# A change to a kernel

A Trainium2 kernel in Tile for eight cores. Each change is traced through the code before it is run; then its result is given, and at the end why.

## The inputs

From the reference program:

~~~python
kernel_name = 'mk_xattn_ffn_d1_seqx_r8_d9a661'
~~~

The reference program's inputs, by name, type and shape, before any split over the cores:

~~~text
x: bfloat16 [2, 512, 128]
ctx_1024: bfloat16 [2, 32, 128]
L0_xattn_Wq: bfloat16 [128, 128]
L0_xattn_Wk: bfloat16 [128, 128]
L0_xattn_Wv: bfloat16 [128, 128]
L0_xattn_Wo: bfloat16 [128, 128]
L0_xattn_bo: bfloat16 [128]
L0_ffn_centroids: bfloat16 [8, 128]
L0_ffn_gamma: bfloat16 [8, 128]
L0_ffn_beta: bfloat16 [8, 128]
L0_ffn_W1: bfloat16 [8, 512, 128]
L0_ffn_b1: bfloat16 [8, 512]
L0_ffn_W2: bfloat16 [8, 128, 512]
L0_ffn_b2: bfloat16 [8, 128]
~~~

## The kernel

This version passes the check below.

~~~python
import numpy as np
import ml_dtypes
from concourse import mybir
import concourse.bass as bass
BF = mybir.dt.bfloat16
F32 = mybir.dt.float32
U32 = mybir.dt.uint32
AF = mybir.ActivationFunctionType
ALU = mybir.AluOpType
AX = mybir.AxisListType
EPS = 1e-5
SCALE = float(np.float32(1.0) / np.sqrt(np.float32(8.0)))
NEG = -1e30
def input_shard_spec():
    return {
        "x": ("core_a", ("core_b", "hbm"), None),
        "ctx_1024": ("core_a", None, None),
    }
def kernel(tc, ins, outs):
    nc = tc.nc
    with tc.tile_pool(name="sb", bufs=1) as sb, \
         tc.tile_pool(name="wk", bufs=3) as wk, \
         tc.tile_pool(name="ps", bufs=1, space=bass.MemoryType.PSUM) as ps:
        with tc.manual_schedule():
            _body(tc, nc, ins, outs[0], sb, wk, ps)
def _body(tc, nc, ins, out, sb, wk, ps):
    def T(shape, dt=BF, name=None):
        return sb.tile(shape, dt, name=name)
    def tp(shape, dt=BF, name=None):
        return ps.tile(shape, dt, name=name, tag="t", bufs=2)
    def hp(shape, dt=F32, name=None):
        return ps.tile(shape, dt, name=name, tag="h", bufs=3)
    V, A, P, PE = nc.vector, nc.scalar, nc.gpsimd, nc.tensor
    ones = T([128, 128], name="ones")
    V.memset(ones[:], 1.0)
    ctx = T([128, 128], name="ctx")
    V.memset(ctx[:], 0.0)
    sm = T([128, 128], name="sm")
    V.memset(sm[:], 0.0)
    zer = T([128, 128], name="zer")
    V.memset(zer[:], 0.0)
    b2p = T([128, 128], name="b2p")
    V.memset(b2p[:], 0.0)
    b1p = T([128, 512], name="b1p")
    V.memset(b1p[:], 0.0)
    b2q = T([128, 128], name="b2q")
    V.memset(b2q[:], 0.0)
    aug = T([128, 128], name="aug")
    V.memset(aug[:], 0.0)
    V.memset(aug[:, 0:1], 1.0)
    IC = T([128, 265], name="IC")
    V.memset(IC[:, 264:265], -1.0 / 128)
    cst = T([128, 3], F32, name="cst")
    V.memset(cst[:, 0:1], EPS)
    V.memset(cst[:, 1:2], float(np.log(SCALE)))
    V.memset(cst[:, 2:3], EPS * EPS)
    iota = T([128, 8], F32, name="iota")
    for e in range(8):
        V.memset(iota[:, e:e + 1], float(e))
    b1x = T([128, 3, 512], name="b1x")
    V.memset(b1x[:], 0.0)
    for i in range(3):
        V.memset(b1x[32 * i + 32:32 * i + 33, i, :], NEG)
    wq_n = T([128, 128], name="wq_n")
    nc.sync.dma_start(out=wq_n[:], in_=ins["L0_xattn_Wq"][:])
    wk_n = T([128, 128], name="wk_n")
    A.dma_start(out=wk_n[:], in_=ins["L0_xattn_Wk"][:])
    A.preload_act_table_set("natural_log_exp_and_others")
    xs = T([128, 128], name="xs")
    nc.sync.dma_start(out=xs[:], in_=ins["x"][0])
    pidt = T([128, 1], U32, name="pidt")
    nc.sync.dma_start(out=pidt[:], in_=nc.partition_id_tensor[:].broadcast_to([128, 1]))
    wv_n = T([128, 128], name="wv_n")
    nc.sync.dma_start(out=wv_n[:], in_=ins["L0_xattn_Wv"][:])
    nc.sync.dma_start(out=sm[0:8], in_=ins["L0_ffn_centroids"][:])
    nc.sync.dma_start(out=sm[8:16], in_=ins["L0_ffn_gamma"][:])
    nc.sync.dma_start(out=sm[16:24], in_=ins["L0_ffn_beta"][:])
    nc.sync.dma_start(out=sm[24:25], in_=ins["L0_xattn_bo"][:].unsqueeze(0))
    w1T = []
    for i in range(4):
        w = T([128, 1024], name=f"w1T{i}")
        nc.sync.dma_start_transpose(
            out=w[:].unsqueeze(1), in_=ins["L0_ffn_W1"][2 * i:2 * i + 2].rearrange("e f d -> (e f) d"))
        w1T.append(w)
    w2T = []
    for i in range(2):
        w = T([128, 4, 512], name=f"w2T{i}")
        nc.sync.dma_start_transpose(
            out=w[:], in_=ins["L0_ffn_W2"][4 * i:4 * i + 4].rearrange("e d f -> (e d) f"))
        w2T.append(w)
    P.dma_start(out=ctx[0:32], in_=ins["ctx_1024"][0])
    ident = T([128, 128], name="ident")
    P.affine_select(out=ident[:], in_=ones[:], pattern=[[-1, 128]], base=0, channel_multiplier=1,
                    compare_op=ALU.is_equal, fill=0.0)
    wo_n = T([128, 128], name="wo_n")
    P.dma_start(out=wo_n[:], in_=ins["L0_xattn_Wo"][:])
    kmg = T([128, 2, 8], name="kmg")
    P.affine_select(out=kmg[:], in_=ones[:, 0:16].rearrange("p (g h) -> p g h", h=8),
                    pattern=[[-64, 2], [-8, 8]], base=0, channel_multiplier=1,
                    compare_op=ALU.is_ge, fill=0.0)
    P.affine_select(out=kmg[:], in_=kmg[:], pattern=[[64, 2], [8, 8]], base=7, channel_multiplier=-1,
                    compare_op=ALU.is_ge, fill=0.0)
    R = T([128, 256], name="R")
    P.affine_select(out=R[:].rearrange("p (h k) -> p h k", k=32),
                    in_=ones[:, 0:32].unsqueeze(1).broadcast_to([128, 8, 32]),
                    pattern=[[0, 8], [-1, 32]], base=0, channel_multiplier=1,
                    compare_op=ALU.is_equal, fill=0.0)
    M0 = T([128, 128], name="M0")
    P.affine_select(out=M0[:], in_=zer[:], pattern=[[1, 128]], base=0, channel_multiplier=-1,
                    compare_op=ALU.is_ge, fill=NEG)
    bm = T([128, 4, 8], name="bm")
    P.affine_select(out=bm[:], in_=ones[:, 0:32].rearrange("p (g h) -> p g h", h=8),
                    pattern=[[-32, 4], [0, 8]], base=0, channel_multiplier=1,
                    compare_op=ALU.is_ge, fill=0.0)
    P.affine_select(out=bm[:], in_=bm[:], pattern=[[32, 4], [0, 8]], base=31, channel_multiplier=-1,
                    compare_op=ALU.is_ge, fill=0.0)
    bmf = bm[:].rearrange("p g e -> p (g e)")
    P.tensor_copy(IC[:, 0:128], ident[:])
    P.tensor_scalar_add(IC[:, 128:256], ident[:], -1.0 / 128)
    P.dma_start(out=b2p[0:5], in_=ins["L0_ffn_b2"][0:5])
    P.dma_start(out=b1p[0:5], in_=ins["L0_ffn_b1"][0:5])
    sel = T([128, 5, 128], name="sel")
    P.affine_select(out=sel[:], in_=ones[:].unsqueeze(1).broadcast_to([128, 5, 128]),
                    pattern=[[-1, 5], [0, 128]], base=0, channel_multiplier=1,
                    compare_op=ALU.is_equal, fill=0.0)
    P.dma_start(out=b1x[0:1], in_=ins["L0_ffn_b1"][5:8].unsqueeze(0))
    P.dma_start(out=b2q[33:98:32], in_=ins["L0_ffn_b2"][5:8])
    dum = ps.tile([128, 128], F32, name="dum", tag="y", bufs=2)
    def warm(n):
        for _ in range(n):
            PE.matmul(dum[:], lhsT=ones[:], rhs=ones[:], start=True, stop=True)
    warm(21)
    pk = tp([128, 256], name="pk")
    PE.transpose(pk[:, 0:128], wk_n[:], ident[:])
    wsum = T([128, 1], F32, name="wsum")
    V.reduce_sum(wsum[:], wq_n[:], axis=AX.X)
    wqc = T([128, 128], name="wqc")
    V.scalar_tensor_tensor(wqc[:], wsum[:].broadcast_to([128, 128]), -1.0 / 128, wq_n[:], op0=ALU.mult, op1=ALU.add)
    kmr = T([128, 8], F32, name="kmr")
    V.tensor_reduce(kmr[:], kmg[:].rearrange("p g h -> p h g"), axis=AX.X, op=ALU.add)
    pq = tp([128, 128], BF, name="pq")
    PE.transpose(pq[:], wqc[:], ident[:])
    pc = hp([128, 128], BF, name="pc")
    PE.transpose(pc[:], ctx[:], ident[:])
    px = hp([128, 128], BF, name="px")
    PE.transpose(px[:], xs[:], ident[:])
    wkT = T([128, 128], name="wkT")
    A.copy(wkT[:], pk[:, 0:128])
    ctxT = T([128, 4, 32], name="ctxT")
    A.copy(ctxT[:], pc[:, 0:32].unsqueeze(1).broadcast_to([128, 4, 32]))
    wqT = T([128, 128], name="wqT")
    V.tensor_copy(wqT[:], pq[:])
    pa = T([128, 1], U32, name="pa")
    V.tensor_scalar(pa[:], pidt[:], 3, None, op0=ALU.bitwise_and)
    xT = T([128, 128], name="xT")
    V.tensor_copy(xT[:], px[:])
    msk = T([128, 128], name="msk")
    V.scalar_tensor_tensor(msk[:], pa[:].broadcast_to([128, 128]), 0.0, M0[:], op0=ALU.is_equal, op1=ALU.mult)
    warm(3)
    pkt = hp([128, 32], name="pkt")
    PE.matmul(pkt[:], lhsT=wkT[:], rhs=ctxT[:, 0, :], start=True, stop=True)
    pqt = tp([128, 128], F32, name="pqt")
    PE.matmul(pqt[:], lhsT=wqT[:], rhs=xT[:], start=True, stop=True)
    warm(1)
    kbd = T([128, 8, 32], name="kbd")
    V.tensor_tensor(
        kbd[:], pkt[:].unsqueeze(1).broadcast_to([128, 8, 32]),
        kmr[:].unsqueeze(2).broadcast_to([128, 8, 32]), op=ALU.mult)
    kbdf = kbd[:].rearrange("p h k -> p (h k)")
    qT = T([128, 128], name="qT")
    A.copy(qT[:], pqt[:])
    st = T([128, 6], F32, name="st")
    mv = T([128, 2], F32, name="mv")
    V.bn_stats(st[:], xs[:])
    V.bn_aggr(mv[:], st[:])
    lv = T([128, 1], F32, name="lv")
    A.activation(lv[:], mv[:, 1:2], AF.Ln, bias=cst[:, 0:1])
    rs = T([128, 1], F32, name="rs")
    A.activation(rs[:], lv[:], AF.Exp, scale=-0.5, bias=cst[:, 1:2])
    sc = [hp([128, 256], name=f"sc{j}") for j in range(2)]
    for j in range(2):
        PE.matmul(sc[j][:], lhsT=msk[:], rhs=R[:], start=True, stop=False, skip_group_check=True)
    for j in range(2):
        r = slice(64 * j, 64 * j + 64)
        PE.matmul(sc[j][:], lhsT=qT[r, :], rhs=kbdf[r, :], start=False, stop=True, skip_group_check=True)
    psm = tp([128, 128], BF, name="psm")
    PE.transpose(psm[:], sm[:], ident[:])
    pv = tp([128, 128], name="pv")
    PE.transpose(pv[:], wv_n[:], ident[:])
    A.copy(IC[:, 256:264], psm[:, 0:8])
    wvT = T([128, 128], name="wvT")
    A.copy(wvT[:], pv[:])
    boB = T([128, 128], name="boB")
    A.copy(boB[:], psm[:, 24:25].broadcast_to([128, 128]))
    gT = T([128, 16], F32, name="gT")
    A.copy(gT[:], psm[:, 8:24])
    warm(4)
    nm = T([128, 16], F32, name="nm")
    sd = T([128, 16, 32], F32, name="sd")
    pr = T([128, 16, 32], name="pr")
    for j in range(2):
        V.tensor_reduce(nm[:, 8 * j:8 * j + 8], sc[j][:].rearrange("p (h k) -> p h k", k=32), axis=AX.X, op=ALU.max)
    for j in range(2):
        V.tensor_tensor(sd[:, 8 * j:8 * j + 8, :], sc[j][:].rearrange("p (h k) -> p h k", k=32),
                        nm[:, 8 * j:8 * j + 8].unsqueeze(2).broadcast_to([128, 8, 32]), op=ALU.subtract)
    pvr = tp([128, 4, 32], F32, name="pvr")
    PE.matmul(pvr[:], lhsT=ctxT[:].rearrange("p a b -> p (a b)"), rhs=wvT[:], start=True, stop=True)
    vx = T([128, 4, 32], name="vx")
    V.tensor_tensor(vx[:], pvr[:], bmf.unsqueeze(1).broadcast_to([128, 4, 32]), op=ALU.mult)
    pwo = tp([128, 265], F32, name="pwo")
    PE.matmul(pwo[:], lhsT=wo_n[:], rhs=IC[:], start=True, stop=True)
    for j in range(2):
        A.activation(pr[:, 8 * j:8 * j + 8, :], sd[:, 8 * j:8 * j + 8, :], AF.Exp, scale=rs[:])
    warm(8)
    prf = pr[:].rearrange("p h k -> p (h k)")
    pT = T([128, 4, 128], name="pT")
    den = T([128, 16], F32, name="den")
    pps = []
    def ptr(g, pp):
        PE.transpose(pp, prf[:, g * 128:(g + 1) * 128], ident[:])
    pp0 = hp([128, 2, 128], BF, name="pp0")
    ptr(0, pp0[:, 0, :])
    ptr(1, pp0[:, 1, :])
    V.reduce_sum(den[:, 0:8], pr[:, 0:8, :], axis=AX.X)
    x2 = ps.tile([128, 256], F32, name="x2", tag="x2")
    PE.matmul(x2[:], lhsT=xT[:], rhs=IC[:, 0:256], start=True, stop=False)
    PE.matmul(x2[:], lhsT=boB[:], rhs=IC[:, 0:256], start=False, stop=False)
    pc8 = tp([128, 8], F32, name="pc8")
    PE.matmul(pc8[:], lhsT=ones[:], rhs=IC[:, 256:264], start=True, stop=True)
    V.reduce_sum(den[:, 8:16], pr[:, 8:16, :], axis=AX.X)
    pp2 = hp([128, 128], BF, name="pp2")
    ptr(2, pp2[:])
    pp3 = hp([128, 128], BF, name="pp3")
    ptr(3, pp3[:])
    A.copy(pT[:, 0:2, :], pp0[:])
    pT2 = T([128, 128], name="pT2")
    V.tensor_copy(pT2[:], pp2[:])
    pT3 = T([128, 128], name="pT3")
    A.copy(pT3[:], pp3[:])
    rec = T([128, 16], F32, name="rec")
    V.reciprocal(rec[:], den[:])
    WW = T([128, 265], name="WW")
    A.copy(WW[:], pwo[:])
    csum = T([128, 8], F32, name="csum")
    A.copy(csum[:], pc8[:])
    warm(3)
    yn = T([128, 128], name="yn")
    def attn_out(i, lhs):
        py = tp([128, 2, 32], F32, name=f"py{i}")
        for g in range(2):
            PE.matmul(py[:, g, :], lhsT=lhs[g], rhs=vx[:, 2 * i + g, :], start=True, stop=True)
        V.tensor_tensor(
            yn[:, 64 * i:64 * i + 64].rearrange("p (h e) -> p h e", e=8),
            py[:].rearrange("p g (h e) -> p (g h) e", e=8),
            rec[:, 8 * i:8 * i + 8].unsqueeze(2).broadcast_to([128, 8, 8]), op=ALU.mult)
    attn_out(0, [pT[:, 0, :], pT[:, 1, :]])
    attn_out(1, [pT2[:], pT3[:]])
    xr = hp([128, 9], F32, name="xr")
    PE.matmul(xr[:], lhsT=xT[:], rhs=IC[:, 256:265], start=True, stop=False)
    PE.matmul(xr[:], lhsT=boB[:], rhs=IC[:, 256:265], start=False, stop=False)
    ys = [ps.tile([128, 3, 128], F32, name=f"y{j}", tag="y", bufs=2) for j in range(2)]
    def yslot(e):
        return ys[e % 2][:, e // 2, :]
    def yinit(e):
        PE.matmul(yslot(e), lhsT=sel[:, e, :], rhs=b2p[:], start=(e < 2), stop=False, skip_group_check=True)
    for e in range(3):
        yinit(e)
    pyt = tp([128, 128], name="pyt")
    PE.transpose(pyt[:], yn[:], ident[:])
    yT = T([128, 128], name="yT")
    V.tensor_copy(yT[:], pyt[:])
    for e in range(3, 5):
        yinit(e)
    PE.matmul(x2[:], lhsT=yT[:], rhs=WW[:, 0:256], start=False, stop=True)
    PE.matmul(xr[:], lhsT=yT[:], rhs=WW[:, 256:265], start=False, stop=True)
    hs = {}
    def bias(e):
        h = hp([128, 4, 128], name=f"h{e}") if e % 5 < 3 else tp([128, 4, 128], F32, name=f"h{e}")
        hs[e] = h
        for c in range(4):
            PE.matmul(h[:, c, :], lhsT=b1p[:, c * 128:(c + 1) * 128], rhs=sel[:, e, :],
                      start=(c == 0), stop=False, skip_group_check=True)
    sq = T([128, 128], name="sq")
    ss = T([128, 1], F32, name="ss")
    A.activation(sq[:], x2[:, 128:256], AF.Square, accum_out=ss[:])
    lv2 = T([128, 2], F32, name="lv2")
    r2 = T([128, 2], F32, name="r2")
    A.activation(lv2[:, 1:2], ss[:], AF.Ln, scale=(1.0 + EPS) / 128, bias=cst[:, 2:3])
    A.activation(r2[:, 1:2], lv2[:, 1:2], AF.Exp, scale=-0.5)
    z = T([128, 128], name="z")
    A.activation(z[:], x2[:, 128:256], AF.Copy, scale=r2[:, 1:2])
    A.activation(lv2[:, 0:1], ss[:], AF.Ln, scale=1.0 / 128, bias=cst[:, 0:1])
    A.activation(r2[:, 0:1], lv2[:, 0:1], AF.Exp, scale=-0.5)
    nmu = T([128, 1], F32, name="nmu")
    V.tensor_copy(nmu[:], xr[:, 8:9])
    S = T([128, 8], F32, name="S")
    V.scalar_tensor_tensor(S[:], csum[:], nmu[:], xr[:, 0:8], op0=ALU.mult, op1=ALU.add)
    mx = T([128, 8], F32, name="mx")
    V.max(mx[:], S[:])
    ix = T([128, 8], U32, name="ix")
    V.max_index(ix[:], mx[:], S[:])
    ixf = T([128, 1], F32, name="ixf")
    V.tensor_copy(ixf[:], ix[:, 0:1])
    V.tensor_scalar(aug[:, 32:128:32], iota[:, 5:8], ixf[:], None, op0=ALU.not_equal)
    V.tensor_scalar(aug[:, 33:128:32], iota[:, 5:8], ixf[:], None, op0=ALU.is_equal)
    for e in range(2):
        bias(e)
    dum2 = tp([128, 128], F32, name="dum2")
    for _ in range(6):
        PE.matmul(dum2[:], lhsT=ones[:], rhs=ones[:], start=True, stop=True)
    bias(2)
    pz = tp([128, 128], name="pz")
    PE.transpose(pz[:], z[:], ident[:])
    pau = tp([128, 128], name="pau")
    PE.transpose(pau[:], aug[:], ident[:])
    zT = T([128, 128], name="zT")
    zTe = {e: T([128, 128], name=f"zT{e}") for e in range(8)}
    def affine(e, eng, src):
        eng.tensor_scalar(zTe[e][:], src, gT[:, e:e + 1], gT[:, 8 + e:9 + e], op0=ALU.mult, op1=ALU.add)
    affine(0, V, pz[:])
    V.tensor_copy(zT[:], pz[:])
    affine(1, V, zT[:])
    affine(2, V, zT[:])
    bias(3)
    augT = T([128, 128], name="augT")
    V.tensor_copy(augT[:], pau[:])
    for e in range(3, 8):
        affine(e, P, zT[:])
    us = T([128, 1], F32, name="us")
    V.tensor_scalar(us[:], mx[:, 0:1], r2[:, 0:1], -80.0, op0=ALU.mult, op1=ALU.max)
    ue = T([128, 1], F32, name="ue")
    al = T([128, 1], F32, name="al")
    gate = T([128, 5], F32, name="gate")
    xk = T([128, 128], F32, name="xk")
    A.copy(xk[:], x2[:, 0:128])
    acc = T([128, 128], F32, name="acc")
    res = T([128, 128], name="res")
    def relu(eng, dst, src):
        if eng is A:
            A.activation(dst, src, AF.Relu)
        else:
            V.tensor_scalar_max(dst, src, 0.0)
    def up(e):
        h = hs[e]
        for c in range(4):
            o = (e % 2) * 512 + c * 128
            PE.matmul(h[:, c, :], lhsT=w1T[e // 2][:, o:o + 128], rhs=zTe[e][:], start=False, stop=(c == 3),
                      skip_group_check=True)
        a = wk.tile([128, 4, 128], BF, name=f"a{e}", tag="a", bufs=5)
        relu(V if e == 5 else A, a[:], h[:])
        return [a[:, c, :] for c in range(4)]
    def biasm(e):
        h = hp([128, 4, 128], name=f"h{e}")
        hs[e] = h
        for c in range(4):
            PE.matmul(h[:, c, :], lhsT=b1x[:, e - 5, c * 128:(c + 1) * 128], rhs=augT[:],
                      start=(c == 0), stop=False, skip_group_check=True)
    def down(e, a):
        dst = yslot(e) if e < 5 else ym[:]
        for c in range(4):
            PE.matmul(dst, lhsT=a[c], rhs=w2T[e // 4][:, c, (e % 4) * 128:(e % 4 + 1) * 128],
                      start=False, stop=(c == 3 and e not in (5, 6)), skip_group_check=True)
    aa = {}
    aa[0] = up(0)
    A.activation(ue[:], us[:], AF.Exp, scale=-1.0)
    aa[1] = up(1)
    bias(4)
    aa[2] = up(2)
    V.scalar_tensor_tensor(acc[:], x2[:, 128:256], r2[:, 0:1], xk[:], op0=ALU.mult, op1=ALU.add)
    V.tensor_scalar_add(ue[:], ue[:], 1.0)
    aa[3] = up(3)
    V.reciprocal(al[:], ue[:])
    V.tensor_scalar(gate[:], iota[:, 0:5], ixf[:], al[:], op0=ALU.is_equal, op1=ALU.mult)
    ym = ps.tile([128, 128], F32, name="ym", tag="x2")
    for e in range(8):
        down(e, aa[e])
        if e < 5:
            V.scalar_tensor_tensor(acc[:], yslot(e), gate[:, e:e + 1], acc[:], op0=ALU.mult, op1=ALU.add)
        if e + 5 < 8:
            biasm(e + 5)
        if e + 4 < 8:
            aa[e + 4] = up(e + 4)
        if e == 3:
            PE.matmul(ym[:], lhsT=augT[:], rhs=b2q[:], start=True, stop=False, skip_group_check=True)
    V.scalar_tensor_tensor(res[:], ym[:], al[:], acc[:], op0=ALU.mult, op1=ALU.add)
    every = T([128, 8, 128], name="every")
    with tc.collective(replica_groups=[list(range(8))], shared_outs=[every[:]], sems=1) as cc:
        (recv,) = cc.sems
        cc.remote_dma_broadcast_einops(every[:], res[:], remote_sem=recv, repeat="R p f -> S p R f")
        cc.wait_inc(recv, 16, acquire=[every[:]])
    nc.sync.dma_start(out=out.rearrange("b (r p) f -> p (b r) f", p=128), in_=every[:])
~~~

## The check

Each version is built for the chip and then run in the instruction-level simulator with its race detector on. The run must end, and the outputs must be finite and agree with the reference within bounds. A version can fail by a data race, a semaphore race, a deadlock, NaN or inf, wrong values, a read of memory that it has not written, or a refusal by the build. The simulator fills memory that was never written with NaN and refuses most reads of bytes that still belong to an earlier tile. Tile gives a tile its slot at its first write; tiles of one tag take their slots in the order in which the code first writes them, while other ready work may be reordered; a deadlock over slots is found when the kernel is built.

## Change 1, to the kernel above

~~~diff
--- before.py
+++ after.py
@@ -58,9 +58,6 @@
     for e in range(8):
         V.memset(iota[:, e:e + 1], float(e))
     b1x = T([128, 3, 512], name="b1x")
-    V.memset(b1x[:], 0.0)
-    for i in range(3):
-        V.memset(b1x[32 * i + 32:32 * i + 33, i, :], NEG)
     wq_n = T([128, 128], name="wq_n")
     nc.sync.dma_start(out=wq_n[:], in_=ins["L0_xattn_Wq"][:])
     wk_n = T([128, 128], name="wk_n")
@@ -123,6 +120,9 @@
     P.affine_select(out=sel[:], in_=ones[:].unsqueeze(1).broadcast_to([128, 5, 128]),
                     pattern=[[-1, 5], [0, 128]], base=0, channel_multiplier=1,
                     compare_op=ALU.is_equal, fill=0.0)
+    P.memset(b1x[:], 0.0)
+    for i in range(3):
+        P.memset(b1x[32 * i + 32:32 * i + 33, i, :], NEG)
     P.dma_start(out=b1x[0:1], in_=ins["L0_ffn_b1"][5:8].unsqueeze(0))
     P.dma_start(out=b2q[33:98:32], in_=ins["L0_ffn_b2"][5:8])
     dum = ps.tile([128, 128], F32, name="dum", tag="y", bufs=2)
@@ -255,9 +255,12 @@
             rec[:, 8 * i:8 * i + 8].unsqueeze(2).broadcast_to([128, 8, 8]), op=ALU.mult)
     attn_out(0, [pT[:, 0, :], pT[:, 1, :]])
     attn_out(1, [pT2[:], pT3[:]])
-    xr = hp([128, 9], F32, name="xr")
-    PE.matmul(xr[:], lhsT=xT[:], rhs=IC[:, 256:265], start=True, stop=False)
-    PE.matmul(xr[:], lhsT=boB[:], rhs=IC[:, 256:265], start=False, stop=False)
+    xrz = tp([128, 320], F32, name="xrz")
+    xr = xrz[:, 0:9]
+    pz = xrz[:, 128:192].bitcast(BF)
+    pau = xrz[:, 256:320].bitcast(BF)
+    PE.matmul(xr, lhsT=xT[:], rhs=IC[:, 256:265], start=True, stop=False)
+    PE.matmul(xr, lhsT=boB[:], rhs=IC[:, 256:265], start=False, stop=False)
     ys = [ps.tile([128, 3, 128], F32, name=f"y{j}", tag="y", bufs=2) for j in range(2)]
     def yslot(e):
         return ys[e % 2][:, e // 2, :]
@@ -272,7 +275,7 @@
     for e in range(3, 5):
         yinit(e)
     PE.matmul(x2[:], lhsT=yT[:], rhs=WW[:, 0:256], start=False, stop=True)
-    PE.matmul(xr[:], lhsT=yT[:], rhs=WW[:, 256:265], start=False, stop=True)
+    PE.matmul(xr, lhsT=yT[:], rhs=WW[:, 256:265], start=False, stop=True)
     hs = {}
     def bias(e):
         h = hp([128, 4, 128], name=f"h{e}") if e % 5 < 3 else tp([128, 4, 128], F32, name=f"h{e}")
@@ -292,9 +295,9 @@
     A.activation(lv2[:, 0:1], ss[:], AF.Ln, scale=1.0 / 128, bias=cst[:, 0:1])
     A.activation(r2[:, 0:1], lv2[:, 0:1], AF.Exp, scale=-0.5)
     nmu = T([128, 1], F32, name="nmu")
-    V.tensor_copy(nmu[:], xr[:, 8:9])
+    V.tensor_copy(nmu[:], xrz[:, 8:9])
     S = T([128, 8], F32, name="S")
-    V.scalar_tensor_tensor(S[:], csum[:], nmu[:], xr[:, 0:8], op0=ALU.mult, op1=ALU.add)
+    V.scalar_tensor_tensor(S[:], csum[:], nmu[:], xrz[:, 0:8], op0=ALU.mult, op1=ALU.add)
     mx = T([128, 8], F32, name="mx")
     V.max(mx[:], S[:])
     ix = T([128, 8], U32, name="ix")
@@ -303,27 +306,18 @@
     V.tensor_copy(ixf[:], ix[:, 0:1])
     V.tensor_scalar(aug[:, 32:128:32], iota[:, 5:8], ixf[:], None, op0=ALU.not_equal)
     V.tensor_scalar(aug[:, 33:128:32], iota[:, 5:8], ixf[:], None, op0=ALU.is_equal)
-    for e in range(2):
+    for e in range(4):
         bias(e)
-    dum2 = tp([128, 128], F32, name="dum2")
-    for _ in range(6):
-        PE.matmul(dum2[:], lhsT=ones[:], rhs=ones[:], start=True, stop=True)
-    bias(2)
-    pz = tp([128, 128], name="pz")
-    PE.transpose(pz[:], z[:], ident[:])
-    pau = tp([128, 128], name="pau")
-    PE.transpose(pau[:], aug[:], ident[:])
+    PE.transpose(pz, z[:], ident[:])
     zT = T([128, 128], name="zT")
     zTe = {e: T([128, 128], name=f"zT{e}") for e in range(8)}
     def affine(e, eng, src):
         eng.tensor_scalar(zTe[e][:], src, gT[:, e:e + 1], gT[:, 8 + e:9 + e], op0=ALU.mult, op1=ALU.add)
-    affine(0, V, pz[:])
-    V.tensor_copy(zT[:], pz[:])
+    affine(0, V, pz)
+    V.tensor_copy(zT[:], pz)
     affine(1, V, zT[:])
     affine(2, V, zT[:])
-    bias(3)
     augT = T([128, 128], name="augT")
-    V.tensor_copy(augT[:], pau[:])
     for e in range(3, 8):
         affine(e, P, zT[:])
     us = T([128, 1], F32, name="us")
@@ -363,9 +357,11 @@
     aa = {}
     aa[0] = up(0)
     A.activation(ue[:], us[:], AF.Exp, scale=-1.0)
+    PE.transpose(pau, aug[:], ident[:])
+    V.tensor_copy(augT[:], pau)
     aa[1] = up(1)
+    aa[2] = up(2)
     bias(4)
-    aa[2] = up(2)
     V.scalar_tensor_tensor(acc[:], x2[:, 128:256], r2[:, 0:1], xk[:], op0=ALU.mult, op1=ALU.add)
     V.tensor_scalar_add(ue[:], ue[:], 1.0)
     aa[3] = up(3)
~~~

### Trace

1. The diff, hunk by hunk.
 - Hunk 1 removes the VectorE memsets of `b1x` (zero fill and three NEG rows).
 - Hunk 2 adds the same four memsets on GpSimd, before the DMA into `b1x[0:1]`.
 - Hunk 3 replaces `xr` (tag "h") by `xrz`, [128, 320] F32, tag "t". It has views `xr` 0:9, `pz` 128:192 as BF and `pau` 256:320 as BF.
 - Hunk 4 renames the final xr matmul's output.
 - Hunk 5 makes `nmu` and `S` read `xrz`.
 - Hunk 6 issues `bias(0..3)` together, drops `dum2` and its six matmuls, drops the separate `pz`/`pau` tiles, and removes the early `pau` transpose and `augT` copy.
 - Hunk 7 puts the `pau` transpose and `augT` copy after `up(0)`, and `bias(4)` after `up(2)`.

2. Writers of `b1x`. Is each byte written before `biasm` reads it, with the values in the right order? `P.memset(b1x[:], 0.0)` covers 128 x 3 x 512 bf16. The loop writes partition 32 in slice 0, 64 in slice 1 and 96 in slice 2. `P.dma_start(out=b1x[0:1], ...)` then overwrites row 0. The tile is in SBUF, so GpSimd may write it. The fill and the NEG rows hit the same partitions, and each Q7 core owns its own 16 partitions, so no core reads or overwrites another's share. The DMA after the memset is an overlapping write on one tracked tile, which gets a semaphore. The first reader is `biasm(5)`, on TensorE, through the same tile. Values and order are those of the old text.

3. Geometry of `xrz`. 320 x 4 = 1280 bytes per partition, below the 2048-byte bank. `xr` takes bytes 0 to 35. `pz` starts at 128 x 4 = 512, and its 64 fp32 words read as 128 bf16 end at 768. `pau` takes 1024 to 1280. Nothing overlaps, and both starts are 4-byte aligned. The transposes write unit-step, even-length bf16 rows, the form in which the Trainium skill's PSUM page says each element lands at its own address. The output dtype equals the dtype of `z`, `aug` and `ident`, all BF. Shapes are [128, 128] on both sides.

4. Does a transpose in this bank destroy the `xr` sum? The page says such a transpose clears the bank's bits and overwrites its own outputs. The `xr` group is start=True, a second matmul, then `PE.matmul(xr, lhsT=yT[:], rhs=WW[:, 256:265], start=False, stop=True)`. That last one is issued on PE before `bias(0)` and `PE.transpose(pz, ...)`, and PE matmuls complete in program order. The group is closed when bits are cleared, and clearing leaves data in place. Between start and stop of `xr`, the other PE writes go to `ys`, `pyt` and `x2`, which are other tiles and so other banks.

5. Bank conflict: could V read `xrz[:, 0:9]` while PE writes `pz`? The columns are disjoint, so a byte-level tracker would give no edge. Tile's tracker for PSUM serialises any two engines on one bank within a tensor, and both views belong to `xrz`. So `pz` waits for the `S` operation, and `pau` waits for `affine(0, V, pz)` and `V.tensor_copy(zT[:], pz)`. Later affines read `zT` in SBUF. The VectorE chain from `S` to `aug` needs nothing after `pz` on PE, so those added edges form no cycle.

6. Slots of tag "h", three. The order is now ..., pp0, pp2, pp3, h0, h1, h2, h5, h6, h7. h0 to h2 need pp0, pp2 and pp3 released, by the `pT`, `pT2` and `pT3` copies, all before `attn_out` in the text and dependent on nothing later. h5 is written after `down(0)`, with h0 released by the ScalarE relu of `up(0)`. h6 and h7 follow h1 and h2 likewise.

7. Slots of tag "t", two. The order is ..., py0, py1, xrz, pyt, h3, h4. py0 and py1 are freed by the `yn` multiplies. xrz takes one slot, call it a, and pyt the other, b. xrz lives until `V.tensor_copy(augT[:], pau)`. h3 is first written by `bias(3)`, on PE ahead of both `pz` and `pau`. Would h3 need slot a, and so wait on a transpose behind it? pyt's last reader is the `yT` copy, which precedes even the yT matmuls. The allocator hands out slots from a free pool, so h3 takes b. A strictly rotating allocator would give a and a cycle, but allocation is from whatever is free, so this closes.

8. h4, with xrz in a and h3 in b. h3 stays until the relu of `up(3)`, after `bias(4)`, so h4 must get a. Its release needs the `pau` transpose, which PE issues between `up(0)` and `up(1)`, and the V copy. V has before that copy only `us`, the affines and earlier work; `us` needs `mx` and `r2`. `bias(4)` sits after `up(2)`, later on PE than `pau`. No cycle. `up(3)` then reads h3, which `bias(3)` filled.

9. Does a moved copy of `augT` stay ahead of its readers? They are `biasm(5..7)` and the `ym` matmul with `b2q`, all in the final loop, after the copy. `aug` columns 32/33, 64/65 and 96/97 are set before the transpose, column 0 and the zeros at the start.

10. Other queues. ScalarE does relu 0, then the `ue` Exp, then relu 1 and 2. `us` is on V ahead of the `augT` copy, so Exp does not hang on it. `acc` reads x2 and `xk` after `augT`, and `ym` still follows x2's last reader in the order of tag "x2". `yinit` and `down` sequences are untouched. Dropping `dum2` removes only throwaway matmuls; nothing reads it.

11. Weighing. The riskiest new access is `bias(3)` taking a "t" slot while `xrz` is held across it. The line that closes it is `V.tensor_copy(yT[:], pyt[:])`, which frees the other slot beforehand. Second is the shared bank of `xr`, `pz` and `pau`, closed by the per-bank serialisation and by the stop=True matmul issued before the transposes. No fault certain on every schedule was found. The forecast is a pass, with a slot deadlock as the residual risk.

Verdict before the run: it passes the check (chance of passing: 77 in 100).

### Result

The version passed the check.

## Why change 1 passed

A near version read memory that it had not written, or went out of bounds:

~~~text
concourse.bass_interp.WorkerFailure: Worker process crashed during simulation: 1 (exit code 1), 2 (exit code 1), 3 (exit code 1), 4 (exit code 1), 5 (exit code 1), 6 (exit code 1), 7 (exit code 1), 8 (exit code 1)
Worker 1 raised RuntimeError: Attempt to read data for psum tensor xrz_345 (id: 21) accessed memory that's potentially conflicting with
- pwo_294 (line 30, id: 13)
(The other workers' errors are in this exception's `raised`, and on stderr.)
~~~

From that version to this one:

~~~diff
--- before.py
+++ after.py
@@ -319,5 +319,4 @@
     affine(2, V, zT[:])
     augT = T([128, 128], name="augT")
-    V.tensor_copy(augT[:], pau)
     for e in range(3, 8):
         affine(e, P, zT[:])
@@ -360,4 +359,5 @@
     A.activation(ue[:], us[:], AF.Exp, scale=-1.0)
     PE.transpose(pau, aug[:], ident[:])
+    V.tensor_copy(augT[:], pau)
     aa[1] = up(1)
     aa[2] = up(2)
~~~

The easiest place to break is the moved pair `PE.transpose(pau, aug[:], ident[:])` and `V.tensor_copy(augT[:], pau)`. Tile takes dependencies from code order, so the copy waits for the transpose only if the transpose is written first. Here it is, and `biasm` and the `ym` matmul read `augT` later still.

The near version left the copy right after `affine(2, V, zT[:])`, ahead of the transpose. It stopped on a read of `xrz` that conflicts with `pwo`. The message names the tensors, not the instruction; the copy is the only differing line. The bytes agree. `pau` covers bytes 1024 to 1279 of the slot, and `pwo`, [128, 265] F32, covered 0 to 1059. In text order tag "t" runs pwo, pc8, py0, py1, xrz, so with alternating slots py0 came between, but its 64 fp32 columns reach only byte 255. Bytes 1024 to 1059 therefore still belonged to `pwo`. The earlier matmuls into `xr` and the `pz` transpose claimed other columns of `xrz`.

The deciding rule, that most reads of bytes still owned by an earlier tile are refused, comes from the check and the message. The other risk, `bias(3)` needing a slot while `xrz` is live, is closed by `V.tensor_copy(yT[:], pyt[:])`, which frees the other one.

The trace in hindsight. The forecast was right. Steps 7 and 8 decided it: they follow the two "t" slots, and step 8 places the `pau` transpose and then the V copy before `bias(4)`. The result settles the doubt over a strictly rotating allocator, since the build found no cycle.

Step 11 ranks the slot and the shared bank highest and never tests whose bytes `pau` held before the transpose, which is what the near version tripped on.

Step 2 is false in "so no core reads or overwrites another's share". Pool cores count from the operand's start partition: row 32 belongs to core 2 in `P.memset(b1x[:], 0.0)` but to core 0 in the memset starting at 32. On trn2 that order needs a completion wait; whether one is emitted is not printed, and a chip was not run.

To carry over. When several results are packed as column ranges of one PSUM tile and a transpose is moved later, check that each reader of a range stands after that range's own writer in the code, since writes to other columns do not claim those bytes.
